# A change to a kernel

A Trainium2 kernel in Tile for eight cores. Each change is traced through the code before it is run; then its result is given, and at the end why.

## The inputs

From the reference program:

~~~python
kernel_name = 'mk_decoder_preln_d1_seqx_r4_e54141'
~~~

The reference program's inputs, by name, type and shape, before any split over the cores:

~~~text
x: bfloat16 [2, 512, 1024]
ctx_4096: bfloat16 [2, 1024, 1024]
L0_attn_Wq: bfloat16 [1024, 1024]
L0_attn_Wk: bfloat16 [1024, 256]
L0_attn_Wv: bfloat16 [1024, 256]
L0_attn_Wo: bfloat16 [1024, 1024]
L0_xattn_x1_scale: bfloat16 [1]
L0_xattn_x1_zp: bfloat16 [1]
L0_xattn_x2_scale: bfloat16 [1]
L0_xattn_x2_zp: bfloat16 [1]
L0_ffn_weight: bfloat16 [1024, 1024]
L0_ffn_bias: bfloat16 [1024]
~~~

## The kernel

This version passes the check below.

~~~python
import numpy as np
import concourse.bass as bass
import concourse.tile as tile
from concourse import mybir
from concourse.libnrt import (
    PhysicalAddress,
    get_dma_mask_from_physical,
    logical_to_physical_core_id,
)
F32 = mybir.dt.float32
BF16 = mybir.dt.bfloat16
FP16 = mybir.dt.float16
I16 = mybir.dt.int16
U8 = mybir.dt.uint8
ALU = mybir.AluOpType
ACTF = mybir.ActivationFunctionType
AX = mybir.AxisListType
ENG = mybir.EngineType
T = 512
D = 1024
NT = 4
KT = 8
HD = 32
P = 128
EPS = 1e-5
CHUNKS = (256, 256, 256, 256)
PIECES = ((0, 0, 512), (1, 0, 256), (1, 256, 256))
SM_SCALE = 1.0 / float(np.sqrt(np.float32(HD)))
def input_shard_spec():
    return {
        "x": ("core_a", None, None),
        "ctx_4096": ("core_a", None, None),
        "L0_attn_Wq": (None, ("core_b", "hbm")),
        "L0_attn_Wk": (None, ("core_b", "hbm")),
        "L0_attn_Wv": (None, ("core_b", "hbm")),
        "L0_ffn_weight": (("core_a", "core_b", "hbm"), None),
    }
def _rope_tables():
    inv = 1.0 / 500000.0 ** (np.arange(0, HD, 2, dtype=np.float32) / np.float32(HD))
    f = np.einsum("i,j->ij", np.arange(T, dtype=np.float32), inv.astype(np.float32))
    cos, sin = np.cos(f), np.sin(f)
    tab = np.concatenate([cos, cos, -sin, sin], axis=1).astype(np.float32)
    return np.ascontiguousarray(tab.reshape(NT, P, 2 * HD).transpose(1, 0, 2))
class _Peer:
    def __init__(self, arm):
        self.rank = arm.logical % 8
        self.base = arm.logical - self.rank
        self.node = arm.node_id_4
        self.phys = arm.pa.phys
    def to(self, r):
        ph = logical_to_physical_core_id(self.base + r, self.node, trn_type="TRN2")
        pa = PhysicalAddress.from_phys(ph)
        return pa.rid, pa.pnc, get_dma_mask_from_physical(self.phys, ph)
def _take(mask, taken, n):
    out = 0
    for e in range(16):
        if n and (mask & ~taken) >> e & 1:
            out |= 1 << e
            n -= 1
    assert n == 0
    return out
def kernel(tc: tile.TileContext, ins: dict, outs: list) -> None:
    nc = tc.nc
    x_d, c_d = ins["x"][0], ins["ctx_4096"][0]
    wq_d, wk_d, wv_d, wo_d = (ins["L0_attn_W" + s] for s in "qkvo")
    wf_d, bias_d = ins["L0_ffn_weight"], ins["L0_ffn_bias"]
    out_d = outs[0][:, :, :].rearrange("b t d -> (b t) d")
    rope_d = nc.inline_tensor(_rope_tables(), name="rope_tab")
    ident_np = np.eye(P, dtype=np.float32)
    ident_d = nc.inline_tensor(ident_np, name="ident_tab")
    with (
        tc.tile_pool(name="per", bufs=1) as per,
        tc.tile_pool(name="wk", bufs=2) as wk,
        tc.tile_pool(name="ps", bufs=1, space=bass.MemoryType.PSUM) as ps,
    ):
        x_sb = per.tile([P, NT, D], BF16, name="x_sb")
        wqkv = per.tile([P, KT, 384], BF16, name="wqkv")
        wo = per.tile([P, KT, D], BF16, name="wo")
        craw = per.tile([P, KT, D], BF16, name="craw")
        cu8 = per.tile([P, KT, D], U8, name="cu8")
        cq = per.tile([P, KT, D], FP16, name="cq")
        wf = per.tile([P, D], BF16, name="wf")
        wfi = per.tile([P, D], I16, name="wfi")
        wfh = per.tile([P, D], FP16, name="wfh")
        wfT = per.tile([P, KT, P], FP16, name="wfT")
        wfA = per.tile([P, 8, KT, P], FP16, name="wfA")
        bias_b = per.tile([P, D], BF16, name="bias_b")
        bias_q = per.tile([P, D], I16, name="bias_q")
        xres = per.tile([P, D], BF16, name="xres")
        rope = per.tile([P, NT, 2 * HD], F32, name="rope")
        ident_b = per.tile([P, P], BF16, name="ident_b")
        ident_h = per.tile([P, P], FP16, name="ident_h")
        sc4 = per.tile([P, 4], BF16, name="sc4")
        sc = per.tile([P, 8], F32, name="sc")
        eps_t = per.tile([P, 1], F32, name="eps_t")
        cst = per.tile([P, 2], F32, name="cst")
        vaug = per.tile([P, NT, 2, HD + 1], BF16, name="vaug")
        qkT = per.tile([P, 4, NT, P], BF16, name="qkT")
        ctxS = per.tile([P, NT, 2, P], BF16, name="ctxS")
        ctxR = per.tile([P, 4, 2, P], BF16, name="ctxR")
        x1 = per.tile([P, D], F32, name="x1")
        x2 = per.tile([P, D], F32, name="x2")
        xh = per.tile([P, D], FP16, name="xh")
        qT = per.tile([P, KT, P], FP16, name="qT")
        gath = [per.tile([P, 8, n], BF16, name=f"gath{i}") for i, n in enumerate(CHUNKS)]
        dum = per.tile([P, T], BF16, name="dum")
        for t in range(NT):
            nc.sync.dma_start(out=x_sb[:, t, :], in_=x_d[t * P : (t + 1) * P, :])
        nc.scalar.dma_start(out=wqkv[:, :, 0:256], in_=wq_d[:, :].rearrange("(p k) n -> p k n", p=P))
        nc.scalar.dma_start(out=wqkv[:, :, 256:320], in_=wk_d[:, :].rearrange("(p k) n -> p k n", p=P))
        nc.scalar.dma_start(out=wqkv[:, :, 320:384], in_=wv_d[:, :].rearrange("(p k) n -> p k n", p=P))
        nc.gpsimd.dma_start(out=ident_b[:], in_=ident_d[:, :])
        nc.gpsimd.dma_start(out=ident_h[:], in_=ident_d[:, :])
        nc.sync.dma_start(out=rope[:], in_=rope_d[:, :, :])
        for i, nm in enumerate(("x1_scale", "x1_zp", "x2_scale", "x2_zp")):
            nc.sync.dma_start(
                out=sc4[:, i : i + 1], in_=ins["L0_xattn_" + nm][:].partition_broadcast(P)
            )
        nc.sync.dma_start(out=wf[:], in_=wf_d[:, :])
        for h in range(2):
            nc.sync.dma_start(
                out=craw[:, 4 * h : 4 * h + 4, :],
                in_=c_d.rearrange("(k p) n -> p k n", p=P)[:, 4 * h : 4 * h + 4, :],
            )
        nc.sync.dma_start(out=wo[:], in_=wo_d[:, :].rearrange("(k p) n -> p k n", p=P))
        pid = nc.sync.partition_id()
        nc.sync.dma_start(out=xres[:], in_=x_d[bass.ds((pid & 3) * P, P), :])
        nc.sync.dma_start(out=bias_b[:], in_=bias_d[:].partition_broadcast(P))
        nc.scalar.preload_act_table_set("natural_log_exp_and_others")
        nc.vector.memset(eps_t[:], EPS)
        nc.vector.memset(cst[:, 0:1], float(np.log(256.0)))
        nc.vector.memset(cst[:, 1:2], -127.5 / 256.0)
        nc.vector.memset(dum[:], 0.0)
        nc.vector.memset(vaug[:], 1.0)
        nc.vector.reciprocal(sc[:, 7:8], sc4[:, 0:1])
        nc.vector.reciprocal(sc[:, 2:3], sc4[:, 2:3])
        nc.vector.tensor_scalar(sc[:, 1:2], sc4[:, 1:2], 1024.0, None, ALU.add)
        nc.vector.tensor_copy(sc[:, 3:4], sc4[:, 3:4])
        nc.vector.tensor_tensor(sc[:, 4:5], sc4[:, 0:1], sc4[:, 2:3], ALU.mult)
        nc.vector.tensor_scalar(sc[:, 5:6], sc[:, 1:2], -1.0, None, ALU.mult)
        nc.vector.tensor_scalar(sc[:, 6:7], sc4[:, 3:4], -1.0, None, ALU.mult)
        nc.scalar.activation(sc[:, 0:1], sc[:, 7:8], ACTF.Ln)
        def ln_stats(srcs):
            st = wk.tile([P, len(srcs), 6], F32, name="bnst", bufs=4)
            for i, s in enumerate(srcs):
                nc.vector.bn_stats(st[:, i, :], s)
            mv = wk.tile([P, 2], F32, name="mv", bufs=4)
            nc.vector.bn_aggr(mv[:], st[:])
            rs = wk.tile([P, 1], F32, name="rs", bufs=4)
            nc.scalar.activation(rs[:], mv[:, 1:2], ACTF.Ln, bias=eps_t[:])
            nc.scalar.activation(rs[:], rs[:], ACTF.Exp, scale=-0.5)
            return mv, rs
        with tc.collective(
            replica_groups=[list(range(8))],
            shared_outs=[wfA[:], ctxR[:]] + [g[:] for g in gath],
            sems=6,
        ) as cc:
            s_wf, s_ctx = cc.sems[0], cc.sems[1]
            s_out = cc.sems[2:6]
            for t in range(NT):
                mv, rs = ln_stats([x_sb[:, t, 0:512], x_sb[:, t, 512:1024]])
                xn = wk.tile([P, D], BF16, name="xn")
                nc.vector.tensor_scalar(
                    xn[:], x_sb[:, t, :], mv[:, 0:1], rs[:], ALU.subtract, ALU.mult
                )
                tp = ps.tile([P, KT, P], BF16, name="tp", bufs=2)
                xnv = xn[:].rearrange("p (a k) -> p k a", k=KT)
                for k in range(KT):
                    nc.tensor.transpose(tp[:, k, :], xnv[:, k, :], ident_b[:])
                xT = wk.tile([P, KT, P], BF16, name="xT")
                nc.vector.tensor_copy(xT[:, 0:4, :], tp[:, 0:4, :])
                nc.scalar.copy(xT[:, 4:8, :], tp[:, 4:8, :])
                mm = ps.tile([P, 384], F32, name="mm", bufs=1)
                for k in range(KT):
                    nc.tensor.matmul(
                        mm[:], lhsT=xT[:, k, :], rhs=wqkv[:, k, :],
                        start=(k == 0), stop=(k == KT - 1),
                    )
                qk = wk.tile([P, 10, 2, 16], BF16, name="qk")
                nc.scalar.copy(qk[:].rearrange("p a b c -> p (a b c)"), mm[:, 0:320])
                nc.scalar.copy(
                    vaug[:, t, :, 0:HD], mm[:, 320:384].rearrange("p (g d) -> p g d", g=2)
                )
                cosb = rope[:, t, 0:HD].unsqueeze(1).to_broadcast([P, 10, HD])
                r1 = wk.tile([P, 10, HD], BF16, name="r1")
                r2 = wk.tile([P, 10, 2, 16], BF16, name="r2")
                nc.vector.tensor_tensor(
                    r1[:], qk[:].rearrange("p a b c -> p a (b c)"), cosb, ALU.mult
                )
                for hf in range(2):
                    sb = rope[:, t, HD + 16 * hf : HD + 16 * hf + 16].unsqueeze(1).to_broadcast([P, 10, 16])
                    nc.vector.tensor_tensor(r2[:, :, hf, :], qk[:, :, 1 - hf, :], sb, ALU.mult)
                qr = wk.tile([P, 4, P], BF16, name="qr")
                r2f = r2[:].rearrange("p a b c -> p a (b c)")
                nc.vector.tensor_tensor(
                    qr[:, 0:2, :].rearrange("p g (h d) -> p (g h) d", d=HD),
                    r1[:, 0:8, :], r2f[:, 0:8, :], ALU.add,
                )
                for g in range(2):
                    nc.vector.tensor_tensor(
                        qr[:, 2 + g, :].rearrange("p (h d) -> p h d", d=HD),
                        r1[:, 8 + g, :].unsqueeze(1).to_broadcast([P, 4, HD]),
                        r2f[:, 8 + g, :].unsqueeze(1).to_broadcast([P, 4, HD]),
                        ALU.add,
                    )
                tq = ps.tile([P, 4, P], BF16, name="tp", bufs=2)
                for i in range(4):
                    nc.tensor.transpose(tq[:, i, :], qr[:, i, :], ident_b[:])
                nc.vector.tensor_copy(qkT[:, :, t, :], tq[:])
                pv = ps.tile([P, 8, HD + 1], F32, name="pv", bufs=1)
                w = (t + 1) * P
                for g in range(2):
                    for hh in range(2):
                        s = ps.tile([P, 2, T], F32, name="s", bufs=2)
                        for i in range(t + 1):
                            for h2 in range(2):
                                r = 32 * (2 * hh + h2)
                                nc.tensor.matmul(
                                    s[:, h2, i * P : (i + 1) * P],
                                    lhsT=qkT[r : r + 32, 2 + g, i, :],
                                    rhs=qkT[r : r + 32, g, t, :],
                                    start=True, stop=True, tile_position=(r, 0),
                                )
                        pt = wk.tile([P, 2, T], BF16, name="pt", bufs=4)
                        nc.scalar.activation(pt[:, :, 0:w], s[:, :, 0:w], ACTF.Exp, scale=SM_SCALE)
                        nc.gpsimd.affine_select(
                            pt[:, :, t * P : w], pt[:, :, t * P : w],
                            pattern=[[0, 2], [1, P]], compare_op=ALU.is_ge, fill=0.0,
                            base=0, channel_multiplier=-1,
                        )
                        for h2 in range(2):
                            for i in range(t + 1):
                                nc.tensor.matmul(
                                    pv[:, 4 * g + 2 * hh + h2, :],
                                    lhsT=pt[:, h2, i * P : (i + 1) * P],
                                    rhs=vaug[:, i, g, :],
                                    start=(i == 0), stop=(i == t),
                                )
                rl = wk.tile([P, 8], F32, name="rl", bufs=4)
                nc.vector.reciprocal(rl[:].unsqueeze(2), pv[:, :, HD : HD + 1])
                cx = wk.tile([P, 2, P], BF16, name="cx")
                nc.vector.tensor_tensor(
                    cx[:].rearrange("p g (h d) -> p (g h) d", d=HD),
                    pv[:, :, 0:HD], rl[:].unsqueeze(2).to_broadcast([P, 8, HD]), ALU.mult,
                )
                tcx = ps.tile([P, 2, P], BF16, name="tp", bufs=2)
                for g in range(2):
                    nc.tensor.transpose(tcx[:, g, :], cx[:, g, :], ident_b[:])
                nc.vector.tensor_copy(ctxS[:, t, :, :], tcx[:])
            nc.gpsimd.tensor_scalar(wfi[:], wf[:], 256.0, 0.0, ALU.mult, ALU.add)
            nc.gpsimd.tensor_copy(wfh[:], wfi[:])
            tw = ps.tile([P, KT, P], FP16, name="tp", bufs=2)
            for k in range(KT):
                nc.tensor.transpose(tw[:, k, :], wfh[:, k * P : (k + 1) * P], ident_h[:])
            nc.vector.tensor_copy(wfT[:], tw[:])
            inc = cc.remote_dma_broadcast_einops(
                wfA[:].rearrange("p r k o -> p r (k o)"), wfT[:].rearrange("p k o -> p (k o)"),
                remote_sem=s_wf, repeat="R p f -> S p R f",
            )
            cc.wait_inc(s_wf, inc, acquire=[wfA[:]])
            for k in range(KT):
                nc.gpsimd.tensor_scalar(
                    cu8[:, k, :], craw[:, k, :], sc[:, 2:3], sc[:, 3:4], ALU.mult, ALU.add
                )
                nc.gpsimd.tensor_scalar(cq[:, k, :], cu8[:, k, :], 1.0, sc[:, 6:7], ALU.mult, ALU.add)
            nc.gpsimd.tensor_scalar(bias_q[:], bias_b[:], 256.0, 0.0, ALU.mult, ALU.add)
            for arm in tc.SwitchCoreId([ENG.Pool], n=256):
                me = _Peer(arm)
                half = me.rank - me.rank % 4
                taken, trs = 0, []
                for j in range(4):
                    rid, pnc, mask = me.to(half + j)
                    m = _take(mask, taken, 4)
                    taken |= m
                    trs.append(
                        bass.RemoteDMATransfer(
                            dma_engine_mask=m,
                            srcs=[ctxS[:, j, :, :].rearrange("p g q -> p (g q)")],
                            dsts=[
                                bass.Dst(
                                    ctxR[:, me.rank % 4, :, :].rearrange("p g q -> p (g q)"),
                                    rid=rid, pnc=pnc, write_sem=s_ctx.sem,
                                )
                            ],
                        )
                    )
                cc.remote_dma_fused(trs)
            cc.wait_inc(s_ctx, 16, acquire=[ctxR[:]])
            wtile = ps.tile([P, T], F32, name="mm", bufs=1)
            def warm(n):
                for _ in range(n):
                    nc.tensor.matmul(wtile[:], lhsT=dum[:, 0:P], rhs=dum[:], start=True, stop=True)
            def rstd(st, bias):
                mv = wk.tile([P, 2], F32, name="mv", bufs=4)
                nc.vector.bn_aggr(mv[:], st[:])
                rs = wk.tile([P, 1], F32, name="rs", bufs=4)
                nc.scalar.activation(rs[:], mv[:, 1:2], ACTF.Ln, bias=eps_t[:])
                nc.scalar.activation(rs[:], rs[:], ACTF.Exp, scale=-0.5, bias=bias)
                return mv, rs
            with tc.manual_schedule(engines={ENG.PE, ENG.Activation, ENG.DVE}):
                a = ps.tile([P, 2, T], F32, name="s", bufs=2)
                st = wk.tile([P, len(PIECES), 6], F32, name="bnst2", bufs=2)
                for i, (n, c0, w) in enumerate(PIECES):
                    nc.tensor.matmul(
                        a[:, n, c0 : c0 + w], lhsT=ident_b[:],
                        rhs=xres[:, n * T + c0 : n * T + c0 + w], start=True, stop=False,
                    )
                    for k in range(KT):
                        nc.tensor.matmul(
                            a[:, n, c0 : c0 + w], lhsT=ctxR[:, k // 2, k % 2, :],
                            rhs=wo[:, k, n * T + c0 : n * T + c0 + w],
                            start=False, stop=(k == KT - 1),
                        )
                    nc.vector.bn_stats(st[:, i, :], a[:, n, c0 : c0 + w])
                    nc.scalar.copy(x1[:, n * T + c0 : n * T + c0 + w], a[:, n, c0 : c0 + w])
                warm(8)
                mv, rs = rstd(st, sc[:, 0:1])
                nb = wk.tile([P, 1], F32, name="nb", bufs=2)
                nc.vector.tensor_scalar(nb[:], mv[:, 0:1], rs[:], sc[:, 1:2], ALU.mult, ALU.subtract)
                b = ps.tile([P, 2, T], F32, name="s", bufs=2)
                tq2 = ps.tile([P, KT, P], FP16, name="tp", bufs=2)
                kk = ((0, 1), (1, 2), (2, 4), (4, 6), (6, 8))
                for k0, k1 in kk:
                    cs = slice(k0 * P, k1 * P)
                    nc.vector.tensor_scalar(xh[:, cs], x1[:, cs], rs[:], nb[:], ALU.mult, ALU.subtract)
                    nc.vector.tensor_scalar(xh[:, cs], xh[:, cs], 1024.0, 1279.0, ALU.max, ALU.min)
                    for k in range(k0, k1):
                        nc.tensor.transpose(tq2[:, k, :], xh[:, k * P : (k + 1) * P], ident_h[:])
                    nc.scalar.activation(
                        qT[:, k0:k1, :], tq2[:, k0:k1, :], ACTF.Identity, bias=sc[:, 5:6]
                    )
                    for k in range(k0, k1):
                        nc.tensor.matmul(
                            b[:, 0, :], lhsT=qT[:, k, :], rhs=cq[:, k, 0:T],
                            start=(k == 0), stop=(k == KT - 1),
                        )
                st = wk.tile([P, len(PIECES), 6], F32, name="bnst2", bufs=2)
                for i, (n, c0, w) in enumerate(PIECES):
                    cs = slice(n * T + c0, n * T + c0 + w)
                    for k in range(KT):
                        if i:
                            nc.tensor.matmul(
                                b[:, n, c0 : c0 + w], lhsT=qT[:, k, :], rhs=cq[:, k, cs],
                                start=(k == 0), stop=(k == KT - 1),
                            )
                    nc.vector.scalar_tensor_tensor(
                        x2[:, cs], b[:, n, c0 : c0 + w], sc[:, 4:5], x1[:, cs], ALU.mult, ALU.add
                    )
                    nc.vector.bn_stats(st[:, i, :], x2[:, cs])
                warm(8)
                mv, rs = rstd(st, cst[:, 0:1])
                nb = wk.tile([P, 1], F32, name="nb", bufs=2)
                nc.vector.tensor_scalar(nb[:], mv[:, 0:1], rs[:], None, ALU.mult)
                xi = per.tile([P, D], I16, name="xi")
                xT3 = per.tile([P, KT, P], FP16, name="xT3")
                tq3 = ps.tile([P, KT, P], FP16, name="tp", bufs=2)
                f = ps.tile([P, 2, T], F32, name="s", bufs=2)
                def ffn(c, k):
                    o0 = sum(CHUNKS[:c])
                    nc.tensor.matmul(
                        f[:, o0 // T, o0 % T : o0 % T + CHUNKS[c]], lhsT=xT3[:, k, :],
                        rhs=wfA[:, o0 // P : (o0 + CHUNKS[c]) // P, k, :],
                        start=(k == 0), stop=(k == KT - 1),
                    )
                for k0, k1 in kk:
                    cs = slice(k0 * P, k1 * P)
                    nc.vector.tensor_scalar(xi[:, cs], x2[:, cs], rs[:], nb[:], ALU.mult, ALU.subtract)
                    nc.vector.tensor_copy(xh[:, cs], xi[:, cs])
                    for k in range(k0, k1):
                        nc.tensor.transpose(tq3[:, k, :], xh[:, k * P : (k + 1) * P], ident_h[:])
                    nc.scalar.copy(xT3[:, k0:k1, :], tq3[:, k0:k1, :])
                    for k in range(k0, k1):
                        ffn(0, k)
                for c, w in enumerate(CHUNKS):
                    o0 = sum(CHUNKS[:c])
                    cs = slice(o0, o0 + w)
                    if c:
                        for k in range(KT):
                            ffn(c, k)
                    o1 = wk.tile([P, w], I16, name=f"o1{w}")
                    nc.scalar.activation(
                        o1[:], f[:, o0 // T, o0 % T : o0 % T + w], ACTF.Identity,
                        bias=cst[:, 1:2], scale=1.0 / 256.0,
                    )
                    o2 = wk.tile([P, w], I16, name=f"o2{w}")
                    nc.vector.tensor_tensor(o2[:], o1[:], bias_q[:, cs], ALU.add)
                    nc.vector.scalar_tensor_tensor(
                        gath[c][:, 0, :], o2[:], 1.0 / 256.0, x2[:, cs], ALU.mult, ALU.add
                    )
            for c, w in enumerate(CHUNKS):
                o0 = sum(CHUNKS[:c])
                for arm in tc.SwitchCoreId([ENG.Pool, ENG.SP], n=256):
                    me = _Peer(arm)
                    if me.rank:
                        rid, pnc, mask = me.to(0)
                        cc.remote_dma(
                            gath[c][:, me.rank, :], gath[c][:, 0, :], remote_sem=s_out[c],
                            pid=pnc, routing_id=rid, dma_engine_mask=_take(mask, 0, 8),
                        )
                    else:
                        cc.wait_inc(s_out[c], 8 * 7, acquire=[gath[c][:]])
                        nc.sync.dma_start(
                            out=out_d[:, o0 : o0 + w].rearrange("(r p) n -> p r n", p=P),
                            in_=gath[c][:],
                        )
~~~

## The check

Each version is built for the chip and then run in the instruction-level simulator with its race detector on. The run must end, and the outputs must be finite and agree with the reference within bounds. A version can fail by a data race, a semaphore race, a deadlock, NaN or inf, wrong values, a read of memory that it has not written, or a refusal by the build. The simulator fills memory that was never written with NaN and refuses most reads of bytes that still belong to an earlier tile. Tile gives a tile its slot at its first write; tiles of one tag take their slots in the order in which the code first writes them, while other ready work may be reordered; a deadlock over slots is found when the kernel is built.

## Change 1, to the kernel above

~~~diff
--- before.py
+++ after.py
@@ -1,3 +1,4 @@
+import ml_dtypes
 import numpy as np
 import concourse.bass as bass
 import concourse.tile as tile
@@ -29,7 +30,7 @@
 def input_shard_spec():
     return {
         "x": ("core_a", None, None),
-        "ctx_4096": ("core_a", None, None),
+        "ctx_4096": ("core_a", ("core_b", "hbm"), None),
         "L0_attn_Wq": (None, ("core_b", "hbm")),
         "L0_attn_Wk": (None, ("core_b", "hbm")),
         "L0_attn_Wv": (None, ("core_b", "hbm")),
@@ -39,7 +40,7 @@
     inv = 1.0 / 500000.0 ** (np.arange(0, HD, 2, dtype=np.float32) / np.float32(HD))
     f = np.einsum("i,j->ij", np.arange(T, dtype=np.float32), inv.astype(np.float32))
     cos, sin = np.cos(f), np.sin(f)
-    tab = np.concatenate([cos, cos, -sin, sin], axis=1).astype(np.float32)
+    tab = np.concatenate([cos, cos, -sin, sin], axis=1).astype(np.float16)
     return np.ascontiguousarray(tab.reshape(NT, P, 2 * HD).transpose(1, 0, 2))
 class _Peer:
     def __init__(self, arm):
@@ -66,19 +67,20 @@
     wf_d, bias_d = ins["L0_ffn_weight"], ins["L0_ffn_bias"]
     out_d = outs[0][:, :, :].rearrange("b t d -> (b t) d")
     rope_d = nc.inline_tensor(_rope_tables(), name="rope_tab")
-    ident_np = np.eye(P, dtype=np.float32)
-    ident_d = nc.inline_tensor(ident_np, name="ident_tab")
+    identh_d = nc.inline_tensor(np.eye(P, dtype=np.float16), name="identh_tab")
+    identb_d = nc.inline_tensor(np.eye(P, dtype=np.float32).astype(ml_dtypes.bfloat16), name="identb_tab")
     with (
         tc.tile_pool(name="per", bufs=1) as per,
         tc.tile_pool(name="wk", bufs=2) as wk,
-        tc.tile_pool(name="ps", bufs=1, space=bass.MemoryType.PSUM) as ps,
     ):
         x_sb = per.tile([P, NT, D], BF16, name="x_sb")
         wqkv = per.tile([P, KT, 384], BF16, name="wqkv")
         wo = per.tile([P, KT, D], BF16, name="wo")
-        craw = per.tile([P, KT, D], BF16, name="craw")
-        cu8 = per.tile([P, KT, D], U8, name="cu8")
-        cq = per.tile([P, KT, D], FP16, name="cq")
+        craw = per.tile([P, 2, D], BF16, name="craw")
+        cu8 = per.tile([P, 2, D], U8, name="cu8")
+        cq = per.tile([P, 4, 2, D], FP16, name="cq")
+        cmy = per.tile([P, 2, D], FP16, name="cmy")
+        rl_all = per.tile([P, NT, 8], F32, name="rl_all")
         wf = per.tile([P, D], BF16, name="wf")
         wfi = per.tile([P, D], I16, name="wfi")
         wfh = per.tile([P, D], FP16, name="wfh")
@@ -87,7 +89,7 @@
         bias_b = per.tile([P, D], BF16, name="bias_b")
         bias_q = per.tile([P, D], I16, name="bias_q")
         xres = per.tile([P, D], BF16, name="xres")
-        rope = per.tile([P, NT, 2 * HD], F32, name="rope")
+        rope = per.tile([P, NT, 2 * HD], FP16, name="rope")
         ident_b = per.tile([P, P], BF16, name="ident_b")
         ident_h = per.tile([P, P], FP16, name="ident_h")
         sc4 = per.tile([P, 4], BF16, name="sc4")
@@ -104,27 +106,27 @@
         qT = per.tile([P, KT, P], FP16, name="qT")
         gath = [per.tile([P, 8, n], BF16, name=f"gath{i}") for i, n in enumerate(CHUNKS)]
         dum = per.tile([P, T], BF16, name="dum")
-        for t in range(NT):
+        def ld_x(t):
             nc.sync.dma_start(out=x_sb[:, t, :], in_=x_d[t * P : (t + 1) * P, :])
-        nc.scalar.dma_start(out=wqkv[:, :, 0:256], in_=wq_d[:, :].rearrange("(p k) n -> p k n", p=P))
-        nc.scalar.dma_start(out=wqkv[:, :, 256:320], in_=wk_d[:, :].rearrange("(p k) n -> p k n", p=P))
-        nc.scalar.dma_start(out=wqkv[:, :, 320:384], in_=wv_d[:, :].rearrange("(p k) n -> p k n", p=P))
-        nc.gpsimd.dma_start(out=ident_b[:], in_=ident_d[:, :])
-        nc.gpsimd.dma_start(out=ident_h[:], in_=ident_d[:, :])
-        nc.sync.dma_start(out=rope[:], in_=rope_d[:, :, :])
+        ld_x(0)
+        ld_x(1)
+        nc.sync.dma_start(out=wqkv[:, :, 0:256], in_=wq_d[:, :].rearrange("(p k) n -> p k n", p=P))
+        ld_x(2)
+        nc.sync.dma_start(out=wqkv[:, :, 256:320], in_=wk_d[:, :].rearrange("(p k) n -> p k n", p=P))
+        nc.sync.dma_start(out=wqkv[:, :, 320:384], in_=wv_d[:, :].rearrange("(p k) n -> p k n", p=P))
+        ld_x(3)
+        nc.scalar.dma_start(out=ident_b[:], in_=identb_d[:, :])
+        nc.scalar.dma_start(out=ident_h[:], in_=identh_d[:, :])
+        nc.scalar.dma_start(out=rope[:], in_=rope_d[:, :, :])
+        nc.sync.dma_start(out=wf[:], in_=wf_d[:, :])
         for i, nm in enumerate(("x1_scale", "x1_zp", "x2_scale", "x2_zp")):
-            nc.sync.dma_start(
+            nc.gpsimd.dma_start(
                 out=sc4[:, i : i + 1], in_=ins["L0_xattn_" + nm][:].partition_broadcast(P)
             )
-        nc.sync.dma_start(out=wf[:], in_=wf_d[:, :])
-        for h in range(2):
-            nc.sync.dma_start(
-                out=craw[:, 4 * h : 4 * h + 4, :],
-                in_=c_d.rearrange("(k p) n -> p k n", p=P)[:, 4 * h : 4 * h + 4, :],
-            )
-        nc.sync.dma_start(out=wo[:], in_=wo_d[:, :].rearrange("(k p) n -> p k n", p=P))
+        nc.sync.dma_start(out=craw[:], in_=c_d.rearrange("(k p) n -> p k n", p=P))
         pid = nc.sync.partition_id()
         nc.sync.dma_start(out=xres[:], in_=x_d[bass.ds((pid & 3) * P, P), :])
+        nc.sync.dma_start(out=wo[:], in_=wo_d[:, :].rearrange("(k p) n -> p k n", p=P))
         nc.sync.dma_start(out=bias_b[:], in_=bias_d[:].partition_broadcast(P))
         nc.scalar.preload_act_table_set("natural_log_exp_and_others")
         nc.vector.memset(eps_t[:], EPS)
@@ -132,14 +134,15 @@
         nc.vector.memset(cst[:, 1:2], -127.5 / 256.0)
         nc.vector.memset(dum[:], 0.0)
         nc.vector.memset(vaug[:], 1.0)
-        nc.vector.reciprocal(sc[:, 7:8], sc4[:, 0:1])
-        nc.vector.reciprocal(sc[:, 2:3], sc4[:, 2:3])
-        nc.vector.tensor_scalar(sc[:, 1:2], sc4[:, 1:2], 1024.0, None, ALU.add)
-        nc.vector.tensor_copy(sc[:, 3:4], sc4[:, 3:4])
-        nc.vector.tensor_tensor(sc[:, 4:5], sc4[:, 0:1], sc4[:, 2:3], ALU.mult)
-        nc.vector.tensor_scalar(sc[:, 5:6], sc[:, 1:2], -1.0, None, ALU.mult)
-        nc.vector.tensor_scalar(sc[:, 6:7], sc4[:, 3:4], -1.0, None, ALU.mult)
-        nc.scalar.activation(sc[:, 0:1], sc[:, 7:8], ACTF.Ln)
+        def prep_scalars():
+            nc.vector.reciprocal(sc[:, 7:8], sc4[:, 0:1])
+            nc.vector.reciprocal(sc[:, 2:3], sc4[:, 2:3])
+            nc.vector.tensor_scalar(sc[:, 1:2], sc4[:, 1:2], 1024.0, None, ALU.add)
+            nc.vector.tensor_copy(sc[:, 3:4], sc4[:, 3:4])
+            nc.vector.tensor_tensor(sc[:, 4:5], sc4[:, 0:1], sc4[:, 2:3], ALU.mult)
+            nc.vector.tensor_scalar(sc[:, 5:6], sc[:, 1:2], -1.0, None, ALU.mult)
+            nc.vector.tensor_scalar(sc[:, 6:7], sc4[:, 3:4], -1.0, None, ALU.mult)
+            nc.scalar.activation(sc[:, 0:1], sc[:, 7:8], ACTF.Ln)
         def ln_stats(srcs):
             st = wk.tile([P, len(srcs), 6], F32, name="bnst", bufs=4)
             for i, s in enumerate(srcs):
@@ -152,118 +155,217 @@
             return mv, rs
         with tc.collective(
             replica_groups=[list(range(8))],
-            shared_outs=[wfA[:], ctxR[:]] + [g[:] for g in gath],
-            sems=6,
+            shared_outs=[wfA[:], ctxR[:], cq[:]] + [g[:] for g in gath],
+            sems=7,
         ) as cc:
             s_wf, s_ctx = cc.sems[0], cc.sems[1]
-            s_out = cc.sems[2:6]
-            for t in range(NT):
-                mv, rs = ln_stats([x_sb[:, t, 0:512], x_sb[:, t, 512:1024]])
-                xn = wk.tile([P, D], BF16, name="xn")
-                nc.vector.tensor_scalar(
-                    xn[:], x_sb[:, t, :], mv[:, 0:1], rs[:], ALU.subtract, ALU.mult
-                )
-                tp = ps.tile([P, KT, P], BF16, name="tp", bufs=2)
-                xnv = xn[:].rearrange("p (a k) -> p k a", k=KT)
-                for k in range(KT):
-                    nc.tensor.transpose(tp[:, k, :], xnv[:, k, :], ident_b[:])
-                xT = wk.tile([P, KT, P], BF16, name="xT")
-                nc.vector.tensor_copy(xT[:, 0:4, :], tp[:, 0:4, :])
-                nc.scalar.copy(xT[:, 4:8, :], tp[:, 4:8, :])
-                mm = ps.tile([P, 384], F32, name="mm", bufs=1)
-                for k in range(KT):
-                    nc.tensor.matmul(
-                        mm[:], lhsT=xT[:, k, :], rhs=wqkv[:, k, :],
-                        start=(k == 0), stop=(k == KT - 1),
-                    )
-                qk = wk.tile([P, 10, 2, 16], BF16, name="qk")
-                nc.scalar.copy(qk[:].rearrange("p a b c -> p (a b c)"), mm[:, 0:320])
-                nc.scalar.copy(
-                    vaug[:, t, :, 0:HD], mm[:, 320:384].rearrange("p (g d) -> p g d", g=2)
-                )
-                cosb = rope[:, t, 0:HD].unsqueeze(1).to_broadcast([P, 10, HD])
-                r1 = wk.tile([P, 10, HD], BF16, name="r1")
-                r2 = wk.tile([P, 10, 2, 16], BF16, name="r2")
-                nc.vector.tensor_tensor(
-                    r1[:], qk[:].rearrange("p a b c -> p a (b c)"), cosb, ALU.mult
-                )
-                for hf in range(2):
-                    sb = rope[:, t, HD + 16 * hf : HD + 16 * hf + 16].unsqueeze(1).to_broadcast([P, 10, 16])
-                    nc.vector.tensor_tensor(r2[:, :, hf, :], qk[:, :, 1 - hf, :], sb, ALU.mult)
-                qr = wk.tile([P, 4, P], BF16, name="qr")
-                r2f = r2[:].rearrange("p a b c -> p a (b c)")
-                nc.vector.tensor_tensor(
-                    qr[:, 0:2, :].rearrange("p g (h d) -> p (g h) d", d=HD),
-                    r1[:, 0:8, :], r2f[:, 0:8, :], ALU.add,
-                )
-                for g in range(2):
+            s_cq = cc.sems[2]
+            s_out = cc.sems[3:7]
+            def tile_attention(ps):
+                rs_t, xn_t, xT_t, mm_t, qk_t, s_t, pt_t, pv_t, cx_t = {}, {}, {}, {}, {}, {}, {}, {}, {}
+                def warm(n):
+                    wt = ps.tile([P, T], F32, name="mm", bufs=1)
+                    for _ in range(n):
+                        nc.tensor.matmul(wt[:], lhsT=dum[:, 0:P], rhs=dum[:], start=True, stop=True)
+                def stats(t):
+                    rs_t[t] = ln_stats([x_sb[:, t, 0:512], x_sb[:, t, 512:1024]])
+                def norm(t):
+                    mv, rs = rs_t[t]
+                    xn_t[t] = wk.tile([P, D], BF16, name="xn")
+                    nc.vector.tensor_scalar(
+                        xn_t[t][:], x_sb[:, t, :], mv[:, 0:1], rs[:], ALU.subtract, ALU.mult
+                    )
+                def trans(t):
+                    tp = ps.tile([P, KT, P], BF16, name="tp", bufs=2)
+                    xnv = xn_t[t][:].rearrange("p (a k) -> p k a", k=KT)
+                    for k in range(KT):
+                        nc.tensor.transpose(tp[:, k, :], xnv[:, k, :], ident_b[:])
+                    xT_t[t] = wk.tile([P, KT, P], BF16, name="xT")
+                    nc.vector.tensor_copy(xT_t[t][:, 0:4, :], tp[:, 0:4, :])
+                    nc.scalar.copy(xT_t[t][:, 4:8, :], tp[:, 4:8, :])
+                def qkv(t):
+                    mm_t[t] = ps.tile([P, 384], F32, name="mm", bufs=1)
+                    for k in range(KT):
+                        nc.tensor.matmul(
+                            mm_t[t][:], lhsT=xT_t[t][:, k, :], rhs=wqkv[:, k, :],
+                            start=(k == 0), stop=(k == KT - 1),
+                        )
+                def evac(t, eng):
+                    mm = mm_t[t]
+                    qk_t[t] = wk.tile([P, 10, 2, 16], BF16, name="qk")
+                    eng(qk_t[t][:].rearrange("p a b c -> p (a b c)"), mm[:, 0:320])
+                    eng(vaug[:, t, :, 0:HD], mm[:, 320:384].rearrange("p (g d) -> p g d", g=2))
+                def ropes(t):
+                    qk = qk_t[t]
+                    cosb = rope[:, t, 0:HD].unsqueeze(1).to_broadcast([P, 10, HD])
+                    r1 = wk.tile([P, 10, HD], BF16, name="r1")
+                    r2 = wk.tile([P, 10, 2, 16], BF16, name="r2")
                     nc.vector.tensor_tensor(
-                        qr[:, 2 + g, :].rearrange("p (h d) -> p h d", d=HD),
-                        r1[:, 8 + g, :].unsqueeze(1).to_broadcast([P, 4, HD]),
-                        r2f[:, 8 + g, :].unsqueeze(1).to_broadcast([P, 4, HD]),
-                        ALU.add,
-                    )
-                tq = ps.tile([P, 4, P], BF16, name="tp", bufs=2)
-                for i in range(4):
-                    nc.tensor.transpose(tq[:, i, :], qr[:, i, :], ident_b[:])
-                nc.vector.tensor_copy(qkT[:, :, t, :], tq[:])
-                pv = ps.tile([P, 8, HD + 1], F32, name="pv", bufs=1)
-                w = (t + 1) * P
-                for g in range(2):
-                    for hh in range(2):
-                        s = ps.tile([P, 2, T], F32, name="s", bufs=2)
+                        r1[:], qk[:].rearrange("p a b c -> p a (b c)"), cosb, ALU.mult
+                    )
+                    for hf in range(2):
+                        sb = rope[:, t, HD + 16 * hf : HD + 16 * hf + 16]
+                        sb = sb.unsqueeze(1).to_broadcast([P, 10, 16])
+                        nc.vector.tensor_tensor(r2[:, :, hf, :], qk[:, :, 1 - hf, :], sb, ALU.mult)
+                    qr = wk.tile([P, 4, P], BF16, name="qr")
+                    r2f = r2[:].rearrange("p a b c -> p a (b c)")
+                    nc.vector.tensor_tensor(
+                        qr[:, 0:2, :].rearrange("p g (h d) -> p (g h) d", d=HD),
+                        r1[:, 0:8, :], r2f[:, 0:8, :], ALU.add,
+                    )
+                    for g in range(2):
+                        nc.vector.tensor_tensor(
+                            qr[:, 2 + g, :].rearrange("p (h d) -> p h d", d=HD),
+                            r1[:, 8 + g, :].unsqueeze(1).to_broadcast([P, 4, HD]),
+                            r2f[:, 8 + g, :].unsqueeze(1).to_broadcast([P, 4, HD]),
+                            ALU.add,
+                        )
+                    qk_t[t] = qr
+                def qtrans(t):
+                    tq = ps.tile([P, 4, P], BF16, name="tp", bufs=2)
+                    for i in range(4):
+                        nc.tensor.transpose(tq[:, i, :], qk_t[t][:, i, :], ident_b[:])
+                    nc.vector.tensor_copy(qkT[:, :, t, :], tq[:])
+                def scores(t, j):
+                    g, hh = divmod(j, 2)
+                    w = (t + 1) * P
+                    s = ps.tile([P, 2, T], F32, name="s", bufs=2)
+                    for i in range(t + 1):
+                        for h2 in range(2):
+                            r = 32 * (2 * hh + h2)
+                            nc.tensor.matmul(
+                                s[:, h2, i * P : (i + 1) * P],
+                                lhsT=qkT[r : r + 32, 2 + g, i, :],
+                                rhs=qkT[r : r + 32, g, t, :],
+                                start=True, stop=True, tile_position=(r, 0),
+                            )
+                    pt = wk.tile([P, 2, T], BF16, name="pt", bufs=4)
+                    nc.scalar.activation(pt[:, :, 0:w], s[:, :, 0:w], ACTF.Exp, scale=SM_SCALE)
+                    nc.gpsimd.affine_select(
+                        pt[:, :, t * P : w], pt[:, :, t * P : w],
+                        pattern=[[0, 2], [1, P]], compare_op=ALU.is_ge, fill=0.0,
+                        base=0, channel_multiplier=-1,
+                    )
+                    pt_t[t, j] = pt
+                def values(t, j):
+                    g, hh = divmod(j, 2)
+                    if j == 0:
+                        pv_t[t] = ps.tile([P, 8, HD + 1], F32, name="pv", bufs=1)
+                    for h2 in range(2):
                         for i in range(t + 1):
-                            for h2 in range(2):
-                                r = 32 * (2 * hh + h2)
-                                nc.tensor.matmul(
-                                    s[:, h2, i * P : (i + 1) * P],
-                                    lhsT=qkT[r : r + 32, 2 + g, i, :],
-                                    rhs=qkT[r : r + 32, g, t, :],
-                                    start=True, stop=True, tile_position=(r, 0),
+                            nc.tensor.matmul(
+                                pv_t[t][:, 2 * j + h2, :],
+                                lhsT=pt_t[t, j][:, h2, i * P : (i + 1) * P],
+                                rhs=vaug[:, i, g, :],
+                                start=(i == 0), stop=(i == t),
+                            )
+                def context(t):
+                    rl, pv = rl_all[:, t, :], pv_t[t]
+                    nc.vector.reciprocal(rl.unsqueeze(2), pv[:, :, HD : HD + 1])
+                    cx = wk.tile([P, 2, P], BF16, name="cx")
+                    nc.vector.tensor_tensor(
+                        cx[:].rearrange("p g (h d) -> p (g h) d", d=HD),
+                        pv[:, :, 0:HD], rl.unsqueeze(2).to_broadcast([P, 8, HD]), ALU.mult,
+                    )
+                    cx_t[t] = cx
+                def context_t(t):
+                    tcx = ps.tile([P, 2, P], BF16, name="tp", bufs=2)
+                    for g in range(2):
+                        nc.tensor.transpose(tcx[:, g, :], cx_t[t][:, g, :], ident_b[:])
+                    nc.vector.tensor_copy(ctxS[:, t, :, :], tcx[:])
+                def ffn_weight():
+                    nc.gpsimd.tensor_scalar(wfi[:], wf[:], 256.0, 0.0, ALU.mult, ALU.add)
+                    nc.gpsimd.tensor_copy(wfh[:], wfi[:])
+                def ffn_weight_t():
+                    tw = ps.tile([P, KT, P], FP16, name="tp", bufs=2)
+                    for k in range(KT):
+                        nc.tensor.transpose(tw[:, k, :], wfh[:, k * P : (k + 1) * P], ident_h[:])
+                    nc.vector.tensor_copy(wfT[:], tw[:])
+                    inc = cc.remote_dma_broadcast_einops(
+                        wfA[:].rearrange("p r k o -> p r (k o)"), wfT[:].rearrange("p k o -> p (k o)"),
+                        remote_sem=s_wf, repeat="R p f -> S p R f",
+                    )
+                    cc.wait_inc(s_wf, inc, acquire=[wfA[:]])
+                def ctx_quant():
+                    for k in range(2):
+                        nc.gpsimd.tensor_scalar(
+                            cu8[:, k, :], craw[:, k, :], sc[:, 2:3], sc[:, 3:4], ALU.mult, ALU.add
+                        )
+                        nc.gpsimd.tensor_scalar(
+                            cmy[:, k, :], cu8[:, k, :], 1.0, sc[:, 6:7], ALU.mult, ALU.add
+                        )
+                    nc.gpsimd.tensor_scalar(bias_q[:], bias_b[:], 256.0, 0.0, ALU.mult, ALU.add)
+                def ctx_send():
+                    for arm in tc.SwitchCoreId([ENG.Pool], n=256):
+                        me = _Peer(arm)
+                        half = me.rank - me.rank % 4
+                        taken, trs = 0, []
+                        for j in range(4):
+                            rid, pnc, mask = me.to(half + j)
+                            m = _take(mask, taken, 4)
+                            taken |= m
+                            trs.append(
+                                bass.RemoteDMATransfer(
+                                    dma_engine_mask=m,
+                                    srcs=[cmy[:].rearrange("p k n -> p (k n)")],
+                                    dsts=[
+                                        bass.Dst(
+                                            cq[:, me.rank % 4, :, :].rearrange("p k n -> p (k n)"),
+                                            rid=rid, pnc=pnc, write_sem=s_cq.sem,
+                                        )
+                                    ],
                                 )
-                        pt = wk.tile([P, 2, T], BF16, name="pt", bufs=4)
-                        nc.scalar.activation(pt[:, :, 0:w], s[:, :, 0:w], ACTF.Exp, scale=SM_SCALE)
-                        nc.gpsimd.affine_select(
-                            pt[:, :, t * P : w], pt[:, :, t * P : w],
-                            pattern=[[0, 2], [1, P]], compare_op=ALU.is_ge, fill=0.0,
-                            base=0, channel_multiplier=-1,
-                        )
-                        for h2 in range(2):
-                            for i in range(t + 1):
-                                nc.tensor.matmul(
-                                    pv[:, 4 * g + 2 * hh + h2, :],
-                                    lhsT=pt[:, h2, i * P : (i + 1) * P],
-                                    rhs=vaug[:, i, g, :],
-                                    start=(i == 0), stop=(i == t),
-                                )
-                rl = wk.tile([P, 8], F32, name="rl", bufs=4)
-                nc.vector.reciprocal(rl[:].unsqueeze(2), pv[:, :, HD : HD + 1])
-                cx = wk.tile([P, 2, P], BF16, name="cx")
-                nc.vector.tensor_tensor(
-                    cx[:].rearrange("p g (h d) -> p (g h) d", d=HD),
-                    pv[:, :, 0:HD], rl[:].unsqueeze(2).to_broadcast([P, 8, HD]), ALU.mult,
-                )
-                tcx = ps.tile([P, 2, P], BF16, name="tp", bufs=2)
-                for g in range(2):
-                    nc.tensor.transpose(tcx[:, g, :], cx[:, g, :], ident_b[:])
-                nc.vector.tensor_copy(ctxS[:, t, :, :], tcx[:])
-            nc.gpsimd.tensor_scalar(wfi[:], wf[:], 256.0, 0.0, ALU.mult, ALU.add)
-            nc.gpsimd.tensor_copy(wfh[:], wfi[:])
-            tw = ps.tile([P, KT, P], FP16, name="tp", bufs=2)
-            for k in range(KT):
-                nc.tensor.transpose(tw[:, k, :], wfh[:, k * P : (k + 1) * P], ident_h[:])
-            nc.vector.tensor_copy(wfT[:], tw[:])
-            inc = cc.remote_dma_broadcast_einops(
-                wfA[:].rearrange("p r k o -> p r (k o)"), wfT[:].rearrange("p k o -> p (k o)"),
-                remote_sem=s_wf, repeat="R p f -> S p R f",
-            )
-            cc.wait_inc(s_wf, inc, acquire=[wfA[:]])
-            for k in range(KT):
-                nc.gpsimd.tensor_scalar(
-                    cu8[:, k, :], craw[:, k, :], sc[:, 2:3], sc[:, 3:4], ALU.mult, ALU.add
-                )
-                nc.gpsimd.tensor_scalar(cq[:, k, :], cu8[:, k, :], 1.0, sc[:, 6:7], ALU.mult, ALU.add)
-            nc.gpsimd.tensor_scalar(bias_q[:], bias_b[:], 256.0, 0.0, ALU.mult, ALU.add)
+                            )
+                        cc.remote_dma_fused(trs)
+                    cc.wait_inc(s_cq, 16, acquire=[cq[:]])
+                units = [(t, j) for t in range(NT) for j in range(4)]
+                before = {
+                    4: lambda: qtrans(1),
+                    5: lambda: (qkv(2), evac(2, nc.vector.tensor_copy), trans(3)),
+                    7: lambda: ropes(2),
+                    8: lambda: (qtrans(2), qkv(3), evac(3, nc.vector.tensor_copy)),
+                    6: lambda: context(0),
+                    9: lambda: (context_t(0), ropes(3)),
+                    10: lambda: context(1),
+                    11: lambda: (ffn_weight(), ffn_weight_t(), prep_scalars(), context_t(1)),
+                    12: lambda: qtrans(3),
+                    13: lambda: (ctx_quant(), ctx_send()),
+                    14: lambda: context(2),
+                    15: lambda: context_t(2),
+                }
+                warm(10)
+                stats(0)
+                stats(1)
+                norm(0)
+                trans(0)
+                norm(1)
+                stats(2)
+                qkv(0)
+                evac(0, nc.scalar.copy)
+                trans(1)
+                norm(2)
+                ropes(0)
+                qkv(1)
+                evac(1, nc.scalar.copy)
+                qtrans(0)
+                trans(2)
+                scores(0, 0)
+                scores(0, 1)
+                stats(3)
+                norm(3)
+                ropes(1)
+                for i, (t, j) in enumerate(units):
+                    if i + 2 < len(units):
+                        before.get(i + 2, lambda: None)()
+                        scores(*units[i + 2])
+                    values(t, j)
+                context(3)
+                context_t(3)
+            with (
+                tc.tile_pool(name="psA", bufs=1, space=bass.MemoryType.PSUM) as ps,
+                tc.manual_schedule(engines={ENG.PE, ENG.Activation, ENG.DVE, ENG.Pool}),
+            ):
+                tile_attention(ps)
             for arm in tc.SwitchCoreId([ENG.Pool], n=256):
                 me = _Peer(arm)
                 half = me.rank - me.rank % 4
@@ -286,7 +388,6 @@
                     )
                 cc.remote_dma_fused(trs)
             cc.wait_inc(s_ctx, 16, acquire=[ctxR[:]])
-            wtile = ps.tile([P, T], F32, name="mm", bufs=1)
             def warm(n):
                 for _ in range(n):
                     nc.tensor.matmul(wtile[:], lhsT=dum[:, 0:P], rhs=dum[:], start=True, stop=True)
@@ -297,27 +398,31 @@
                 nc.scalar.activation(rs[:], mv[:, 1:2], ACTF.Ln, bias=eps_t[:])
                 nc.scalar.activation(rs[:], rs[:], ACTF.Exp, scale=-0.5, bias=bias)
                 return mv, rs
-            with tc.manual_schedule(engines={ENG.PE, ENG.Activation, ENG.DVE}):
-                a = ps.tile([P, 2, T], F32, name="s", bufs=2)
+            with (
+                tc.tile_pool(name="psB", bufs=1, space=bass.MemoryType.PSUM) as ps,
+                tc.manual_schedule(engines={ENG.PE, ENG.Activation, ENG.DVE}),
+            ):
+                wtile = ps.tile([P, T], F32, name="wt", bufs=1)
+                a = [ps.tile([P, T], F32, name="acc", bufs=5) for _ in PIECES]
                 st = wk.tile([P, len(PIECES), 6], F32, name="bnst2", bufs=2)
                 for i, (n, c0, w) in enumerate(PIECES):
                     nc.tensor.matmul(
-                        a[:, n, c0 : c0 + w], lhsT=ident_b[:],
+                        a[i][:, 0:w], lhsT=ident_b[:],
                         rhs=xres[:, n * T + c0 : n * T + c0 + w], start=True, stop=False,
                     )
                     for k in range(KT):
                         nc.tensor.matmul(
-                            a[:, n, c0 : c0 + w], lhsT=ctxR[:, k // 2, k % 2, :],
+                            a[i][:, 0:w], lhsT=ctxR[:, k // 2, k % 2, :],
                             rhs=wo[:, k, n * T + c0 : n * T + c0 + w],
                             start=False, stop=(k == KT - 1),
                         )
-                    nc.vector.bn_stats(st[:, i, :], a[:, n, c0 : c0 + w])
-                    nc.scalar.copy(x1[:, n * T + c0 : n * T + c0 + w], a[:, n, c0 : c0 + w])
+                    nc.vector.bn_stats(st[:, i, :], a[i][:, 0:w])
+                    nc.scalar.copy(x1[:, n * T + c0 : n * T + c0 + w], a[i][:, 0:w])
                 warm(8)
                 mv, rs = rstd(st, sc[:, 0:1])
                 nb = wk.tile([P, 1], F32, name="nb", bufs=2)
                 nc.vector.tensor_scalar(nb[:], mv[:, 0:1], rs[:], sc[:, 1:2], ALU.mult, ALU.subtract)
-                b = ps.tile([P, 2, T], F32, name="s", bufs=2)
+                b = [ps.tile([P, T], F32, name="acc", bufs=5) for _ in PIECES]
                 tq2 = ps.tile([P, KT, P], FP16, name="tp", bufs=2)
                 kk = ((0, 1), (1, 2), (2, 4), (4, 6), (6, 8))
                 for k0, k1 in kk:
@@ -331,7 +436,7 @@
                     )
                     for k in range(k0, k1):
                         nc.tensor.matmul(
-                            b[:, 0, :], lhsT=qT[:, k, :], rhs=cq[:, k, 0:T],
+                            b[0][:], lhsT=qT[:, k, :], rhs=cq[:, k // 2, k % 2, 0:T],
                             start=(k == 0), stop=(k == KT - 1),
                         )
                 st = wk.tile([P, len(PIECES), 6], F32, name="bnst2", bufs=2)
@@ -340,11 +445,11 @@
                     for k in range(KT):
                         if i:
                             nc.tensor.matmul(
-                                b[:, n, c0 : c0 + w], lhsT=qT[:, k, :], rhs=cq[:, k, cs],
+                                b[i][:, 0:w], lhsT=qT[:, k, :], rhs=cq[:, k // 2, k % 2, cs],
                                 start=(k == 0), stop=(k == KT - 1),
                             )
                     nc.vector.scalar_tensor_tensor(
-                        x2[:, cs], b[:, n, c0 : c0 + w], sc[:, 4:5], x1[:, cs], ALU.mult, ALU.add
+                        x2[:, cs], b[i][:, 0:w], sc[:, 4:5], x1[:, cs], ALU.mult, ALU.add
                     )
                     nc.vector.bn_stats(st[:, i, :], x2[:, cs])
                 warm(8)
@@ -354,11 +459,11 @@
                 xi = per.tile([P, D], I16, name="xi")
                 xT3 = per.tile([P, KT, P], FP16, name="xT3")
                 tq3 = ps.tile([P, KT, P], FP16, name="tp", bufs=2)
-                f = ps.tile([P, 2, T], F32, name="s", bufs=2)
+                f = [ps.tile([P, T], F32, name="acc", bufs=5) for _ in CHUNKS]
                 def ffn(c, k):
                     o0 = sum(CHUNKS[:c])
                     nc.tensor.matmul(
-                        f[:, o0 // T, o0 % T : o0 % T + CHUNKS[c]], lhsT=xT3[:, k, :],
+                        f[c][:, 0 : CHUNKS[c]], lhsT=xT3[:, k, :],
                         rhs=wfA[:, o0 // P : (o0 + CHUNKS[c]) // P, k, :],
                         start=(k == 0), stop=(k == KT - 1),
                     )
@@ -379,7 +484,7 @@
                             ffn(c, k)
                     o1 = wk.tile([P, w], I16, name=f"o1{w}")
                     nc.scalar.activation(
-                        o1[:], f[:, o0 // T, o0 % T : o0 % T + w], ACTF.Identity,
+                        o1[:], f[c][:, 0:w], ACTF.Identity,
                         bias=cst[:, 1:2], scale=1.0 / 256.0,
                     )
                     o2 = wk.tile([P, w], I16, name=f"o2{w}")
~~~

### Trace

1. The diff, hunk by hunk.
 - `ml_dtypes` is imported. The `ctx_4096` shard gains `("core_b", "hbm")` on its rows.
 - The rope table and the `rope` tile become FP16. Two identity tables replace one.
 - The pool `ps` is split into `psA` and `psB`. `craw`, `cu8` and `cq` change shape; `cmy` and `rl_all` are new.
 - Loads are reordered and moved between queues. The scalar preparation becomes `prep_scalars()`.
 - `cq[:]` joins `shared_outs`, `sems` goes from 6 to 7, and `s_out` becomes `cc.sems[3:7]`.
 - The attention loop becomes a hand-ordered pipeline under `manual_schedule`, Pool included.
 - `a`, `b` and `f` become lists of one-bank tiles with tag `acc`, 5 slots. `wtile` gets tag `wt`.

2. Context shard. The old local rows were 1024, read as k=8. Four shards leave 256 rows, so `"(k p) n -> p k n"` gives k=2, matching `craw` [P, 2, D]. Does the shard index equal `me.rank % 4`? The same axis pair splits the columns of Wq, and that result is placed by `ctxR[:, me.rank % 4, :, :]` and multiplied by `wo[:, k]` with `k // 2, k % 2`. Context rows (2r+kk)*128+p land in `cq[:, r, kk, :]` and are read as `cq[:, k // 2, k % 2, cs]`. For k=5 that is r=2, kk=1, global row block 5. This closes.

3. DMA dtypes. The Trainium skill says a cast during DMA needs the GpSimd queue. `ident_b` and `ident_h` moved to the scalar queue, but their tables are now bf16 and fp16, and `rope` is fp16 on both sides, so no cast is left there. `sc4` moved the other way, to GpSimd, which is allowed. Legal.

4. `psA` space. `tp` is 8*128*2 = 2048 B, two slots, 2 banks. `mm` is one bank (`wt` is 2048 B, `mm_t` 1536 B). `s` is 4096 B, two slots, 4 banks. `pv` is 8*33*4 = 1056 B, one bank. The total is 8. In `psB`, `wt` 1 + `acc` 5 + `tp` 2 = 8. Both fit. In SBUF, `craw`, `cu8` and `rope` shrink by more than `cmy` and `rl_all` add.

5. Production order for the pipeline's first trips. `norm(0)`, `trans(0)`, `norm(1)`, `qkv(0)`, `evac(0)`, `trans(1)`, `norm(2)`, `ropes(0)`, `qkv(1)`, `evac(1)`, `qtrans(0)`, `trans(2)`, scores of units 0 and 1, `stats(3)`, `norm(3)`, `ropes(1)`.
 - `xn` has two slots: `norm(2)` takes the one `trans(0)` has read, and `norm(3)` the one `trans(1)` has read.
 - `xT`: `trans(2)` comes after `qkv(0)`, and `trans(3)` after `qkv(1)`.
 - `mm`, one slot: `qkv(1)` follows `evac(0)`.
 - The four `mv`/`rs` pairs exactly fill `bufs=4`.

6. Middle trips, with `before[i + 2]` run at loop index i.
 - i=2 runs `qtrans(1)`, then scores of unit 4 = (1,0).
 - i=3 runs `qkv(2)`, `evac(2)`, `trans(3)`. The `qk` slot it takes was last read by `ropes(0)`.
 - i=5 runs `ropes(2)`. i=6 runs `qtrans(2)`, `qkv(3)`, `evac(3)`, then unit 8 = (2,0).
 - i=7 runs `ropes(3)`. i=10 runs `qtrans(3)`, then unit 12 = (3,0).
 Every `qkT` and `vaug` slice is therefore produced before its first read. `qr` has at most two live tiles.

7. Can `pv`, with one slot, close a cycle? `values(0, 3)` is at i=3. `context(0)` is `before[6]`, at i=4, placed before `values(1, 0)` in the same trip. `context(1)` is at i=8 before `values(2, 0)`, and `context(2)` at i=12 before `values(3, 0)`. The last read always precedes the next first write in code order, so no cycle closes here. `pt`: scores run two units ahead, so at most three tiles live in four slots. `s` is read by its own `Exp` inside `scores`. `cx`: `context_t(0)` at i=7 precedes `context(1)` at i=8, and so on; `context_t(2)` runs at i=13.

8. Accumulation in the `pv` bank. Each head's group runs i=0..t without another group of that bank between, so a `start` clears only bits of finished groups. The Trainium skill says the bits, not the data, are cleared. Finished sums stay.

9. Row tiles. `scores` writes r=64*hh into `s[:, 0]` and r=64*hh+32 into `s[:, 1]`, which are different banks (2048 B per h2). The page on PSUM warns of two row tiles in one bank. With j alternating slots, a slot always sees the same hh, and reuse waits for the `Exp` anyway. Closed.

10. Waits that stall Pool in order. At i=9, `ffn_weight()` on Pool precedes the PE transposes of `wfh`, the DVE copy to `wfT`, the broadcast, then `cc.wait_inc(s_wf, inc...)`. At i=11 come `ctx_quant()`, `ctx_send()` and `cc.wait_inc(s_cq, 16...)`. Could a peer be blocked before sending? Each core sends before it waits, and what a send needs comes earlier in the same code order on every engine. An `affine_select` behind the wait is only delayed. How `SwitchCoreId` behaves inside a manual region with Pool listed is not in the printed lines.

11. Semaphores. `s_cq` is index 2, `s_out` indices 3 to 6: four for four chunks, seven in all. Each core receives four transfers of four engines each, 16 increments, as the wait asks. No other increment goes to `s_cq`. `cmy` is 2*1024 FP16, equal to one `cq` block, and is never rewritten after the send.

12. Scalars. `prep_scalars()` runs at i=9. The first readers of `sc` are `ctx_quant()` at i=11 and `rstd(st, sc[:, 0:1])` in the second region. `Ln` still reads `sc[:, 7:8]` after its reciprocal. In order.

13. `acc` slots. a0..a2 take three. b0 and b1 take the other two, and b2 needs a released `a`. Each `a` is last read by `bn_stats` and the copy to `x1`, earlier in code. f0..f3 reuse `a` and `b` tiles already read by the `x2` step. No cycle. Piece widths 512, 256, 256 and chunks of 256 fit one bank. `wtile` is assigned before `warm(8)` is called.

14. `psB` takes banks of `psA`. The attention tiles are all evacuated in code by `context_t(3)`, and Tile orders reuse of slots. No read in `psB` precedes a `start=True` write.

15. Numbers. FP16 rope values have a finer mantissa than the bf16 `qk` and `r1` they multiply into. The evacuation change from ACT to DVE copies the same values to bf16. The quantization arithmetic is unchanged.

16. Weighing. No race, cycle, missing write or illegal operand came out of the steps. The riskiest new access is the PE read of `cq`, written only by the `remote_dma_fused` transfers. `cc.wait_inc(s_cq, 16, acquire=[cq[:]])` closes it, with 4*4 increments. The remaining doubt is the core switch inside the manual region. The forecast is a pass.

Verdict before the run: it passes the check (chance of passing: 77 in 100).

### Result

The version passed the check.

## Why change 1 passed

A near version deadlocked:

~~~text
concourse.bass_interp.DeadlockException: Deadlock detected!
Tile pv_393 (needed by I-394, InstMatmult from kernel.py::256) is waiting for a slot of tag 'pv' (without tag= or offset=, a tile's tag is its name) of pool 'psA' (bufs=1); all of that tag's slots are held by pv_324.
If the tiles on a line above must be live at the same time, raise bufs= for their tag or give some of them another tag.
Core 0, ins I-395, InstMatmult from kernel.py::256 deadlocked waiting for instruction I-394, InstMatmult from kernel.py::256 to start in instruction I-395
[cut]
~~~

From that version to this one:

~~~diff
--- before.py
+++ after.py
@@ -163,5 +163,5 @@
             s_out = cc.sems[3:7]
             def tile_attention(ps):
-                rs_t, xn_t, xT_t, mm_t, qk_t, s_t, pt_t, pv_t = {}, {}, {}, {}, {}, {}, {}, {}
+                rs_t, xn_t, xT_t, mm_t, qk_t, s_t, pt_t, pv_t, cx_t = {}, {}, {}, {}, {}, {}, {}, {}, {}
                 def warm(n):
                     wt = ps.tile([P, T], F32, name="mm", bufs=1)
@@ -268,7 +268,9 @@
                         pv[:, :, 0:HD], rl.unsqueeze(2).to_broadcast([P, 8, HD]), ALU.mult,
                     )
+                    cx_t[t] = cx
+                def context_t(t):
                     tcx = ps.tile([P, 2, P], BF16, name="tp", bufs=2)
                     for g in range(2):
-                        nc.tensor.transpose(tcx[:, g, :], cx[:, g, :], ident_b[:])
+                        nc.tensor.transpose(tcx[:, g, :], cx_t[t][:, g, :], ident_b[:])
                     nc.vector.tensor_copy(ctxS[:, t, :, :], tcx[:])
                 def ffn_weight():
@@ -323,9 +325,12 @@
                     7: lambda: ropes(2),
                     8: lambda: (qtrans(2), qkv(3), evac(3, nc.vector.tensor_copy)),
-                    9: lambda: (context(0), ropes(3)),
-                    11: lambda: (ffn_weight(), ffn_weight_t(), prep_scalars(), context(1)),
+                    6: lambda: context(0),
+                    9: lambda: (context_t(0), ropes(3)),
+                    10: lambda: context(1),
+                    11: lambda: (ffn_weight(), ffn_weight_t(), prep_scalars(), context_t(1)),
                     12: lambda: qtrans(3),
                     13: lambda: (ctx_quant(), ctx_send()),
                     14: lambda: context(2),
+                    15: lambda: context_t(2),
                 }
                 warm(10)
@@ -356,4 +361,5 @@
                     values(t, j)
                 context(3)
+                context_t(3)
             with (
                 tc.tile_pool(name="psA", bufs=1, space=bass.MemoryType.PSUM) as ps,
~~~

The easiest place to break is the single `pv` slot: `ps.tile([P, 8, HD + 1], F32, name="pv", bufs=1)`, inside a `manual_schedule` that fixes PE and DVE order. `values(1, 0)` runs at i=4 and is the first write of the second `pv`. The slot is free only once `context(0)` has read the first one.

This version has `6: lambda: context(0)`. Entry 6 runs at i=4, and `before.get(i + 2, ...)` stands before `values(t, j)`. `values(0, 3)` was at i=3, so the sums are complete. `context(1)` at i=8 precedes `values(2, 0)`, and `context(2)` at i=12 precedes `values(3, 0)`.

The near version had `9: lambda: (context(0), ropes(3))`, so the read came at i=7. Its message says `pv_393` waits for the slot held by `pv_324`. PE stood at that write. On DVE, the copy in `qtrans(2)` at i=6 stands before `context(0)` and needs PE transposes queued behind the blocked write. That cycle follows from the code; the message gives the slot wait itself.

The rule: with one slot, a read of a tile must precede the next tile's first write in code order, or neither it nor anything ahead of it in its engine's fixed order may need that write or work queued behind it. It comes from the message and the code.

On a chip. No chip run of this version is shown, and a pass in the simulator leaves that open.

The trace in hindsight. The forecast was right. Step 7 decided it: `context(0)` at i=4 before `values(1, 0)` in the same trip, then i=8 and i=12, all recounted as correct.

Step 10 is false in "Waits that stall Pool in order" and in "An `affine_select` behind the wait is only delayed". By default `cc.wait_inc` executes nothing and holds no engine. Later accesses to `wfA` and `cq` wait, and no `affine_select` is among them.

Step 16 calls the PE read of `cq` the riskiest access; the near version shows the `pv` slot was the place that broke.

Step 2 took the shard index by analogy with Wq's split, and steps 10 and 16 left `SwitchCoreId` under `manual_schedule` with Pool open. The pass settles both for the simulator.

To carry over. When a loop is turned into a hand-ordered pipeline under `manual_schedule`, list for each one-slot tag the trip of its last read and the trip of the next tile's first write. The read must come first, or neither it nor anything ahead of it in its engine's fixed order may need that write or work queued behind it.
